# A change to a kernel

A Trainium2 kernel in raw Bass. Each change is traced through the code before it is run; then its result is given, and at the end why.

## The inputs

From the reference program:

~~~python
kernel_name = 'mk_xattn_ffn_d1_seqx_r8_2c07eb'
~~~

The reference program's inputs, by name, type and shape:

~~~text
x: float32 [16, 56, 256]
ctx_512: float32 [16, 1500, 64]
L0_xattn_Wq: float32 [256, 256]
L0_xattn_Wkv_expand: float32 [512, 64]
L0_xattn_Wout: float32 [256, 256]
L0_ffn_w_gate: float32 [1024, 256]
L0_ffn_w_up: float32 [1024, 256]
L0_ffn_w_down: float32 [256, 1024]
~~~

## The kernel

This version passes the check below. Parts that the changes do not touch are left out, as marked.

~~~python
from contextlib import ExitStack
from concourse import mybir
F32, BF16, F16 = mybir.dt.float32, mybir.dt.bfloat16, mybir.dt.float16
ALU = mybir.AluOpType
ACT = mybir.ActivationFunctionType
AX_X = mybir.AxisListType.X
P = 128
EPS = 1e-5
NEG = -3.0e38
MAGIC = 1.5 * 2.0 ** 23
CODED = MAGIC + 0x4600
NT_SLOT0 = 8
GU0 = NT_SLOT0
HT0 = GU0 + 2
DN0 = HT0 + 1
OP_SLOTS = [3, 4, 5, 6, 7, 8, 9]
AMAX_SLOTS = [4, 5, 6, 7, 8, 10, 11]
XQ_SLOTS = [5, 6, 7, 8, 10, 12, 13]
LN1_SLOTS = {-1: [1, 2], 0: [3], 1: [4], 2: [5], 3: [6]}
ABS_SLOTS = {(1, 'vector'): [0], (2, 'scalar'): [1], (3, 'scalar'): [2]}
MEAN_SLOTS = [2, 3, 4]
ROUND_SLOTS = [3, 3, 4, 4, 5, 5]
SIGN_SLOTS = [4, 4, 5, 5, 6, 6]
WARM_PRODUCTS = 9
WARM_MORE = {('wkvT', 1): 3, ('ctxT', 0): 1}
X_PARTS = [(0, 1), (1, 3), (3, 7)]
SYNC_LOADS = ['x0', 'ctx0', 'ctx1', 'x1', 'x2', 'f0', 'wo0', 'f1', 'f2']
ACT_LOADS = ['wkv0', 'ctx2', 'ctx3', 'wq0', 'tables']
K_FIRST, K_REST, K_ALL = (0, 1), (1, 4), (0, 4)
MISC_JOBS = {-1: [('wkvT', 0), ('wkvT', 1), ('ctxT', 0), ('wqT', 0), ('k', 0, K_FIRST, (0, 1)), ('xT', 0), ('q', 0, 1),
                  ('ctxT', 1)],
             0: [('k', 0, K_REST, (0,)), ('k', 1, K_ALL, (0,)), ('k', 0, K_REST, (1,)), ('k', 1, K_ALL, (1,)),
                 ('xT', 1), ('q', 1, 2), ('v', 0), ('v', 2)],
             1: [('xT', 2), ('xT', 3), ('q', 2, 4)],
             2: [('v', 1), ('v', 3)],
             3: [('woT', 0), ('xT', 4), ('xT', 5), ('q', 4, 6)],
             4: [('xT', 6)],
             5: [('q', 6, 8)]}
VECTOR_READS = [('wkvT', 1), ('ctxT', 0), ('k', 0, K_FIRST, (0, 1)), ('k', 0, K_REST, (1,)), ('k', 1, K_ALL, (1,)), ('xT', 1)]
SUB_BEHIND = {0: 2, 1: 2}
KEY_GROUPS = [[(1, 2), (2, 4)], [(0, 2), (2, 4)]]
WIDENINGS = {0: [(0, 0, 0), (0, 1, 0), (0, 0, 1), (0, 1, 1)],
             2: [(1, 0, 0), (1, 1, 0)],
             3: [(1, 0, 1), (1, 1, 1)]}
ROUNDER = [('gpsimd', 'gpsimd'), ('gpsimd', 'gpsimd'), ('gpsimd', 'gpsimd'), ('gpsimd', 'gpsimd'), ('gpsimd', 'gpsimd'),
           ('gpsimd', 'gpsimd'), ('vector', 'gpsimd')]
FINISHER = ['gpsimd', 'gpsimd', 'gpsimd', 'gpsimd', 'gpsimd', 'vector', 'vector']
def xattn_ffn(nc, x, ctx_512, wq, wkv, wout, w_gate, w_up, w_down, out):
    B, S, C = x.shape
    L = ctx_512.shape[2]
    I = w_gate.shape[0]
    HD = 16
    R = 3
    NB = 4
    NH = C // HD
    T = B * S
    NT = T // P
    HALVES = C // P
    NP = B // 2
    PJ = NP // 2
    Q = 64
    RH = Q // HD
    HV = HD + 1
    CT = 2 * 2 * S
    KT = PJ * 2 * S
    VB = 4
    NC8 = I // P
    GC = 512
    NG = I // GC
    HC = GC // P
    WN = I * C
    WF = WN // P
    PIECE = 1024
    NPIECE = WF // PIECE
    SCALE = float(HD) ** -0.5
    assert T % P == 0 and S <= Q and HALVES == 2 and NG == 2 and KT <= 512 and NT == 7 and L == Q and NP == GU0
    SLOTS = DN0 + NT
    OP_AT = {s: t for t, s in enumerate(OP_SLOTS)}
    AMAX_AT = {s: t for t, s in enumerate(AMAX_SLOTS)}
    for slots in (OP_SLOTS, AMAX_SLOTS, MEAN_SLOTS, ROUND_SLOTS, SIGN_SLOTS):
        assert slots == sorted(slots)
    assert len(OP_AT) == len(AMAX_AT) == NT
    DV = 1
    assert [t for s in sorted(LN1_SLOTS) for t in LN1_SLOTS[s]] == list(range(DV, NT)) and max(LN1_SLOTS) <= OP_SLOTS[0]
    K_JOBS = [job for s in sorted(MISC_JOBS) for job in MISC_JOBS[s] if job[0] == "k"]
    Q_JOBS = [job for s in sorted(MISC_JOBS) for job in MISC_JOBS[s] if job[0] == "q"]
    misc = {s: list(MISC_JOBS.get(s, [])) for s in range(-1, SLOTS)}
    for w in range(3):
        misc[MEAN_SLOTS[w]] += [("mean", w)]
    for t in range(NT):
        misc[XQ_SLOTS[t]] += [("xqT", t)]
    def ht_halves(t):
        return [("ht", t, 0), ("ht", t, 1)] if t == NT - 1 else [("ht", t, None)]
    misc_no = {job: n for n, job in enumerate(misc[-1])}
    for s in range(SLOTS):
        at_jobs = [("aT", s - 2)] if 0 <= s - 2 < NP - 1 else []
        tr_jobs = [("tr", s - 1, 0), ("tr", s - 1, 1)] if 0 <= s - 1 < NP else []
        op_jobs = [("op", OP_AT[s])] if s in OP_AT else []
        pv_jobs = [("pv", s - 1)] if 0 <= s - 1 < NP else []
        ht_jobs = ht_halves(s - HT0) if 0 <= s - HT0 < NT else []
        dn_jobs = [("dn", s - DN0)] if 0 <= s - DN0 < NT else []
        at_last = [("aT", NP - 1)] if s == NP else []
        for job in at_jobs + tr_jobs + misc[s] + op_jobs + pv_jobs + at_last + ht_jobs + dn_jobs:
            misc_no[job] = len(misc_no)
    def reader(job):
        return "vector" if job in VECTOR_READS else "scalar"
    with ExitStack() as ctx:
        def sb(name, shape, dt=F32):
            return ctx.enter_context(nc.sbuf_tensor(name, shape, dt))
        def sem(name):
            return ctx.enter_context(nc.semaphore(name))
# ... lines 112 to 118 left out
        xnT = sb("xnT", [P, HALVES, T])
        wqT = sb("wqT", [P, HALVES, C])
        woT = sb("woT", [P, HALVES, C])
        wkvT = sb("wkvT", [P, 2 * C])
        ctxT = sb("ctxT", [P, KT + Q - S])
        kT = sb("kT", [P, 2, HALVES, KT])
        k_wide = sb("k_wide", [P, 2, HALVES, RH, KT])
        qT = sb("qT", [P, HALVES, B, Q])
        v_wide = sb("v_wide", [P, B, NH // 2, 2 * HV])
# ... lines 128 to 136 left out
        causal = sb("causal", [P, S], BF16)
        head_mask = sb("head_mask", [P, 2 * RH])
        parity_mask = sb("parity_mask", [P, 2])
        minus_half = sb("minus_half", [P, 2])
# ... lines 141 to 163 left out
        hT = sb("hT", [P, 2, NC8, P], BF16)
        o_sb = k_wide[:, 0, 0, :, :].rearrange("p h k -> p (h k)").rearrange("p (t c) -> p t c", t=NT)
        g_sb = wf_sb[:, 0, :].rearrange("p (n i) -> p n i", n=2)
        h_int = wf_sb[:, 1, :].rearrange("p (n c i) -> p n c i", n=2, c=NG)
        SC = ctx.enter_context(nc.psum_tensor("sc", [P, 4, 512], F32))
        MI = [ctx.enter_context(nc.psum_tensor(f"bank{i}", [P, 512], F32)) for i in range(NB)]
# ... lines 170 to 183 left out
        veps_first, rstd_first, xn_first = sem("veps_first"), sem("rstd_first"), sem("xn_first")
        kw_ready = [[sem(f"kw_ready{c}{g}") for g in range(len(KEY_GROUPS[c]))] for c in range(2)]
        misc_written = sem("misc_written")
        misc_read = [sem(f"misc_read{i}") for i in range(NB)]
# ... lines 188 to 202 left out
        def rounded(t, c):
            e = ROUNDER[t][c]
            return hint_ready[e, c], sum(ROUNDER[i][c] == e for i in range(t + 1))
        def wait_read(eng, *jobs):
            for bank in range(NB):
                counts = [misc_no[j] // NB + 1 for j in jobs if misc_no[j] % NB == bank]
                if counts:
                    eng.wait_ge(misc_read[bank], max(counts))
        def misc_read_at(job):
            return misc_read[misc_no[job] % NB], misc_no[job] // NB + 1
        def finished(t):
            if FINISHER[t] == "vector":
                return misc_read_at(("dn", t))
            return o_ready, FINISHER[:t + 1].count("gpsimd")
        CONSTS = ["ident", "minus_half", "head_mask", "sel", "causal", "ident_h"]
        def const(eng, name):
            eng.wait_ge(const_ready, CONSTS.index(name) + 1)
        def x_part(t):
            return next(i for i, (a, b) in enumerate(X_PARTS) if a <= t < b)
        def widen(eng, ops, c, hf, g):
            j0, j1 = KEY_GROUPS[c][g]
            cols = slice(2 * S * j0, 2 * S * j1)
            n = 2 * S * (j1 - j0)
            const(eng, "head_mask")
            wait_read(eng, *[job for job in K_JOBS if job[1] == c and job[2][0] <= j0 < job[2][1] and hf in job[3]])
            ops.tensor_tensor(k_wide[:, c, hf, :, cols], kT[:, c, hf, None, cols].to_broadcast([P, RH, n]),
                              head_mask[:, 0:RH, None].to_broadcast([P, RH, n]),
                              ALU.mult).then_inc(kw_ready[c][g], 1)
        x_v = x.rearrange("b s c -> (b s) c").rearrange("(t p) c -> p t c", p=P)
        out_v = out.rearrange("b s c -> (b s) c").rearrange("(t p) c -> p t c", p=P)
        def round_h(eng, ops, engine, t, c):
            if ROUNDER[t][c] != engine:
                return
            eng.wait_ge(r_ready, t + 1)
            if t >= 2:
                eng.wait_ge(misc_written, misc_no[("ht", t - 2, None)] + 1)
            ops.tensor_scalar(h_int[:, t % 2, c, :], h_sb[:, t % 3, GC * c:GC * c + GC], r_tok[:, 1, t:t + 1], CODED,
                              ALU.mult, ALU.add).then_inc(hint_ready[engine, c], 1)
        block = ctx.enter_context(nc.Block())
        def load(eng, name):
            kind, i = (name[:-1], int(name[-1])) if name[-1].isdigit() else (name, 0)
            if kind == "x":
                a, b = X_PARTS[i]
                eng.dma_start(x_sb[:, a:b, :], x_v[:, a:b, :]).then_inc(x_in[i], 16)
            elif kind == "ctx":
                eng.dma_start(ctx_sb[S // 2 * i:S // 2 * i + S // 2, :, :],
                              ctx_512[i::4, 0:S, :].rearrange("b (k e) l -> k b (e l)", e=2)).then_inc(ctx_in, 16)
            elif kind == "wkv":
                eng.dma_start(wkv_sb[:, :, :], wkv.rearrange("(p o) c -> p o c", o=4)).then_inc(wkv_in, 16)
            elif kind == "wq":
                eng.dma_start(wq_sb[:, :, :], wq.rearrange("(o p) c -> p o c", p=P)).then_inc(wq_in, 16)
            elif kind == "wo":
                eng.dma_start(wo_sb[:, :, :], wout.rearrange("(o p) c -> p o c", p=P)).then_inc(wo_in, 16)
            else:
                w = (w_gate, w_up, w_down)[i]
                eng.dma_start(wf_sb[:, i, :].rearrange("p (a c) -> p a c", c=w.shape[1]),
                              w.rearrange("(a p) c -> p a c", p=P)).then_inc(wf_in[i], 16)
        def read_misc(eng, copy, job):
            n = misc_no[job]
            kind, i = job[0], job[1]
            bank = MI[n % NB]
            eng.wait_ge(misc_written, n + 1)
            if kind == "wkvT":
                last = copy(wkvT[:, :].rearrange("l (p o) -> l o p", o=4)[:, 2 * i:2 * i + 2, :],
                            bank[:, 0:2 * P].rearrange("l (o p) -> l o p", o=2))
            elif kind == "ctxT":
                last = copy(ctxT[:, KT // 2 * i:KT // 2 * i + KT // 2].rearrange("l (k e) -> l e k", e=2),
                            bank[:, 0:KT // 2].rearrange("l (e k) -> l e k", e=2))
            elif kind == "k" and job[2] == K_FIRST:
                const(eng, "head_mask")
                for hf in job[3]:
                    last = nc.vector.tensor_tensor(k_wide[:, i, hf, :, 0:2 * S],
                                                   bank[:, None, 2 * S * hf:2 * S * hf + 2 * S].to_broadcast([P, RH, 2 * S]),
                                                   head_mask[:, 0:RH, None].to_broadcast([P, RH, 2 * S]), ALU.mult)
            elif kind == "k":
                (j0, j1), hfs = job[2:]
                width = 2 * S * (j1 - j0)
                last = copy(kT[:, i, hfs[0]:hfs[-1] + 1, 2 * S * j0:2 * S * j1],
                            bank[:, 0:len(hfs) * width].rearrange("p (i k) -> p i k", i=len(hfs)))
            elif kind in ("wqT", "woT"):
                last = copy((wqT if kind == "wqT" else woT)[:, :, :],
                            bank[:, :].rearrange("p (i o) -> p i o", i=HALVES))
            elif kind == "xT":
                last = copy(xnT[:, :, P * i:P * i + P], bank[:, 0:C].rearrange("p (i o) -> p i o", i=HALVES))
            elif kind == "q":
                p0, p1 = job[1:]
                last = copy(qT[:, :, 2 * p0:2 * p1, 0:S],
                            bank[:, 0:2 * CT * (p1 - p0) // 2].rearrange("p (i b q) -> p i b q", i=HALVES, q=S), scale=SCALE)
            elif kind == "v":
                eng.wait_ge(pads_ready, 1)
                for par in range(2):
                    last = copy(v_wide[:, VB * i:VB * i + VB, :, HV * par:HV * par + HD],
                                bank[:, :].rearrange("p (b h d) -> p b h d", b=VB, d=HD),
                                scale=parity_mask[:, par:par + 1])
            elif kind == "mean":
                last = copy(w_scale[:, i:i + 1], bank[:, 0:1], bias=EPS)
            elif kind == "tr":
                if i >= 2:
                    eng.wait_ge(misc_written, misc_no[("pv", i - 2)] + 1)
                n0 = 4 * 2 * S * job[2]
                last = nc.scalar.activation(pT[:, i % 2, n0:n0 + 4 * 2 * S].rearrange("p (m b q) -> p m b q", m=4, b=2),
                                            bank[:, :].rearrange("p (m b q) -> p m b q", m=4, b=2)[:, :, :, 0:S], ACT.Exp)
            elif kind == "aT":
                last = copy(attnT[:, :, 2 * S * i:2 * S * i + 2 * S].rearrange("p i (b q) -> p i b q", b=2),
                            bank[:, 0:C].rearrange("p (i b q) -> p i b q", i=HALVES, b=2)[:, :, :, 0:S])
            elif kind == "xqT":
                codes = bank[:, :].bitcast(F16)[:, 0:C].rearrange("p (i o) -> p i o", i=HALVES)
                last = copy(xqT[:, i, :, :], codes, scale=256.0, bias=-1536.0)
            elif kind == "ht":
                if i >= 2:
                    eng.wait_ge(misc_written, misc_no[("dn", i - 2)] + 1)
                c0, c1 = (0, NC8) if job[2] is None else (HC * job[2], HC * job[2] + HC)
                codes = bank[:, :].bitcast(F16)[:, 0:P * (c1 - c0)]
                last = copy(hT[:, i % 2, c0:c1, :], codes.rearrange("p (c q) -> p c q", q=P), scale=256.0, bias=-1536.0)
            last.then_inc(misc_read[n % NB], 1)
        @block.sync
        def _(sp):
            for name in SYNC_LOADS:
                load(sp, name)
            for w in range(3):
                dst = wT[:, w, :, :, :].rearrange("p a k o -> p (a k) o") if w < 2 else \
                    wdT[:, :, :, :].rearrange("p k c o -> p (k c) o")
                sp.wait_ge(tern_ready, NPIECE * (w + 1))
                sp.dma_start_transpose(dst, tern[:, w, :]).then_inc(wt_in[w], 16)
            for t in range(NT):
                sp.wait_ge(*finished(t))
                sp.dma_start(out_v[:, t, :], o_sb[:, t, :]).then_inc(out_done, 16)
            sp.wait_ge(out_done, 16 * NT)
        @block.gpsimd
        def _(pool):
            def done(ins):
                ins.then_inc(const_ready, 1)
            def diagonal(ap, base, cols):
                return nc.gpsimd.affine_select(out=ap, in_=ap, compare_op=ALU.not_equal, fill=1.0, base=base,
                                               pattern=[[-1, cols]], channel_multiplier=1)
            own = sem("pool_chain")
            n = [0]
            def link(ins):
                n[0] += 1
                ins.then_inc(own, 1)
                pool.wait_ge(own, n[0])
            link(nc.gpsimd.memset(ident[:, :], 0.0))
            done(diagonal(ident[:, :], 0, P))
            done(nc.gpsimd.memset(minus_half[:, :], -0.5))
            link(nc.gpsimd.memset(head_mask[:, :], 1.0))
            link(nc.gpsimd.affine_select(out=head_mask[:, :], in_=head_mask[:, :], compare_op=ALU.is_ge, fill=0.0,
                                         base=0, pattern=[[-HD, 2 * RH]], channel_multiplier=1))
            link(nc.gpsimd.affine_select(out=head_mask[:, :], in_=head_mask[:, :], compare_op=ALU.is_ge, fill=0.0,
                                         base=HD - 1, pattern=[[HD, 2 * RH]], channel_multiplier=-1))
            done(nc.gpsimd.tensor_tensor(head_mask[:, 0:RH], head_mask[:, 0:RH], head_mask[:, RH:2 * RH], ALU.add))
            link(nc.gpsimd.memset(sel[:, :], 0.0))
            link(diagonal(sel[:, :], 0, Q))
# ... lines 355 to 358 left out
            done(nc.gpsimd.affine_select(out=causal[Q:, :], in_=causal[Q:, :], compare_op=ALU.is_ge, fill=NEG,
                                         base=0, pattern=[[-1, S]], channel_multiplier=1))
            const(pool, "causal")
            link(nc.gpsimd.memset(ident_h[:, :], 0.0))
            done(diagonal(ident_h[:, :], 0, P))
            def moments_to_factors(i):
                pool.wait_ge(mv_ready, i + 1)
                nc.gpsimd.tensor_scalar(veps[:, i:i + 1], mv[:, i:i + 1, 1], 1.0, EPS,
                                        ALU.mult, ALU.add).then_inc(veps_ready, 1)
                nc.gpsimd.tensor_scalar(negm[:, i:i + 1], mv[:, i:i + 1, 0], -1.0, 1.0,
                                        ALU.mult, ALU.mult).then_inc(negm_ready, 1)
            def power(i):
                pool.wait_ge(veps_ready, i + 1 - DV)
                nc.gpsimd.tensor_tensor(rstd[:, i:i + 1], veps[:, i:i + 1], minus_half[:, 0:1],
                                        ALU.pow).then_inc(rstd_ready, 1)
            def normalise(i, t, dst, ready):
                pool.wait_ge(negm_ready, i + 1 - DV)
                pool.wait_ge(rstd_ready, i + 1 - DV)
                nc.gpsimd.tensor_scalar(dst, x_sb[:, t, :], negm[:, i:i + 1], rstd[:, i:i + 1],
                                        ALU.add, ALU.mult).then_inc(ready, 1)
            def first_layer_norm(s):
                for t in LN1_SLOTS.get(s, []):
                    moments_to_factors(t)
                    power(t)
                    if t >= 4:
                        pool.wait_ge(misc_written, misc_no[("xT", t - 4)] + 1)
                    normalise(t, t, xn_sb[:, t % 4, :], xn_ready)
            for t in range(DV):
# ... lines 387 to 390 left out
            def widen_k(s):
                for c, hf, g in WIDENINGS.get(s, []):
                    widen(pool, nc.gpsimd, c, hf, g)
            def second_variance(s):
                if s in OP_AT:
                    moments_to_factors(NT + OP_AT[s])
            def second_rstd(s):
                if s in OP_AT:
                    power(NT + OP_AT[s])
            def second_layer_norm(s):
                if s in OP_AT:
                    t = OP_AT[s]
                    if t >= 2:
                        pool.wait_ge(y_amax_ready, t - 1)
                        pool.wait_ge(yint_ready, t - 1)
                    normalise(NT + t, t, y_sb[:, t % 2, :], yn_ready)
            def round_tokens(s):
                if s in AMAX_AT:
                    t = AMAX_AT[s]
                    pool.wait_ge(y_ready, t + 1)
                    if t >= 2:
                        pool.wait_ge(misc_written, misc_no[("xqT", t - 2)] + 1)
                    nc.gpsimd.tensor_scalar(y_int[:, t % 2, :], y_sb[:, t % 2, :], r_tok[:, 0, t:t + 1], CODED,
                                            ALU.mult, ALU.add).then_inc(yint_ready, 1)
            def round_weights(s):
                for i in range(3 * NPIECE):
                    if s == ROUND_SLOTS[i]:
                        w, c = divmod(i, NPIECE)
                        pool.wait_ge(w_inv_ready, w + 1)
                        piece = wf_sb[:, w, PIECE * c:PIECE * c + PIECE]
                        nc.gpsimd.tensor_scalar(piece, piece, w_inv[:, w:w + 1], MAGIC, ALU.mult,
                                                ALU.add).then_inc(w_int_ready, 1)
            def round_gated(s, c):
                t = s - GU0
                if 0 <= t < NT:
                    round_h(pool, nc.gpsimd, "gpsimd", t, c)
            def add_residual(s):
                t = s - DN0
                if 0 <= t < NT and FINISHER[t] != "vector":
                    wait_read(pool, ("dn", t))
                    nc.gpsimd.tensor_tensor(o_sb[:, t, :], o_sb[:, t, :], x_sb[:, t, :],
                                            ALU.add).then_inc(o_ready, 1)
# ... lines 433 to 449 left out
        def _(act):
            def load_tables(function):
                nc.scalar.activation(table_out[:, :], table_in[:, :], function)
            for name in ACT_LOADS:
# ... lines 454 to 456 left out
                else:
                    load(act, name)
            def copy(dst, src, scale=1.0, bias=0.0):
                return nc.scalar.activation(dst, src, ACT.Copy, scale=scale, bias=bias)
            for job in misc[-1]:
                if reader(job) == "scalar":
                    read_misc(act, copy, job)
            def read_misc_banks(s, first, last):
                jobs = [job for job in misc[s] if reader(job) == "scalar"]
                for job in jobs[first:last]:
                    read_misc(act, copy, job)
            def read_attention(u):
                if 0 <= u < NP:
                    read_misc(act, copy, ("aT", u))
            def exponentials(s):
                u = s - 1
                if 0 <= u < NP:
                    read_misc(act, copy, ("tr", u, 0))
                    read_misc(act, copy, ("tr", u, 1))
                if u == NP - 1:
                    load_tables(ACT.Silu)
            def sum_magnitudes(s):
                for w in ABS_SLOTS.get((s, "scalar"), []):
                    act.wait_ge(wf_in[w], 16)
                    nc.scalar.activation(tern[:, w, :], wf_sb[:, w, :], ACT.Abs,
                                         accum_out=asum[:, w:w + 1]).then_inc(asum_ready[w], 1)
            def ternary_signs(s):
                for i in range(3 * NPIECE):
                    if s == SIGN_SLOTS[i]:
                        act.wait_ge(w_int_ready, i + 1)
                        w, c = divmod(i, NPIECE)
                        cols = slice(PIECE * c, PIECE * c + PIECE)
                        nc.scalar.activation(tern[:, w, cols], wf_sb[:, w, cols], ACT.Sign,
                                             bias=minus_magic[:, :]).then_inc(tern_ready, 1)
            def silu_gate(s, c):
                t = s - GU0
                if 0 <= t < NT:
                    act.wait_ge(gu_scale_ready, t + 1)
                    j = 4 * t + 2 * c
                    act.wait_ge(gu_written, j + 1)
                    if t >= 2:
                        act.wait_ge(h_ready, NG * (t - 2) + c + 1)
                    nc.scalar.activation(g_sb[:, t % 2, GC * c:GC * c + GC], SC[:, j % 4, :], ACT.Silu,
                                         scale=s_out[:, 0, t:t + 1]).then_inc(silu_ready, 1)
            def read_gated(s):
                if 0 <= s - HT0 < NT:
                    read_misc(act, copy, ht_halves(s - HT0)[0])
            def scale_down_product(s):
                t = s - DN0
                if 0 <= t < NT and FINISHER[t] != "vector":
                    n = misc_no[("dn", t)]
                    act.wait_ge(misc_written, n + 1)
                    act.wait_ge(dn_scale_ready, t + 1)
                    nc.scalar.activation(o_sb[:, t, :], MI[n % NB][:, 0:C], ACT.Copy,
                                         scale=s_out[:, 2, t:t + 1]).then_inc(misc_read[n % NB], 1)
            for s in range(NT_SLOT0):
                read_attention(s - 2)
                exponentials(s)
                read_misc_banks(s, 0, None)
                ternary_signs(s)
                sum_magnitudes(s)
            for s in range(NT_SLOT0, SLOTS):
                if s == NT_SLOT0:
                    read_attention(s - 2)
                exponentials(s)
                read_misc_banks(s, 0, None)
                silu_gate(s, 0)
                if s == NT_SLOT0:
# ... lines 525 to 529 left out
        def _(dve):
            def copy(dst, src, scale=None, bias=None):
                if bias is not None:
                    return nc.vector.tensor_scalar(dst, src, 1.0 if scale is None else scale, bias, ALU.mult, ALU.add)
                if scale is not None:
                    return nc.vector.tensor_scalar(dst, src, scale, 1.0, ALU.mult, ALU.mult)
                return nc.vector.tensor_copy(dst, src)
            nc.vector.memset(table_in[:, :], 0.0).then_inc(table_in_ready, 1)
# ... lines 538 to 544 left out
            nc.vector.memset(qT[:, :, :, S:], 0.0)
            nc.vector.memset(ctxT[:, KT:], 0.0)
            nc.vector.memset(pT[:, :, NH // 2 * 2 * S:], 1.0)
            nc.vector.memset(shifted[:, :, :, S:], NEG).then_inc(pads_ready, 1)
            def ln1_moments(first, last):
                for t in range(first, last):
                    dve.wait_ge(x_in[x_part(t)], 16)
                    nc.vector.bn_stats(stats[:, t, :], x_sb[:, t, :]).then_inc(stats_ready, 1)
                for t in range(first, last):
                    dve.wait_ge(stats_ready, t + 1)
                    nc.vector.bn_aggr(mv[:, t, :], stats[:, t, :]).then_inc(mv_ready, 1)
            def scores_of(u):
                b = 2 * (u % 2)
                return SC[:, b:b + 2, 0:2 * CT].rearrange("p r (h k) -> p r h k", k=S)
            for t in range(DV):
                ln1_moments(t, t + 1)
                dve.wait_ge(mv_ready, t + 1)
                nc.vector.tensor_scalar(veps[:, t:t + 1], mv[:, t, 1:2], 1.0, EPS,
                                        ALU.mult, ALU.add).then_inc(veps_first, 1)
            for t in range(DV):
                dve.wait_ge(rstd_first, t + 1)
                nc.vector.tensor_scalar(xn_sb[:, t, :], x_sb[:, t, :], mv[:, t, 0:1], rstd[:, t:t + 1],
                                        ALU.subtract, ALU.mult).then_inc(xn_first, 1)
            for job in misc[-1]:
                if reader(job) == "vector":
                    read_misc(dve, copy, job)
            nc.vector.memset(mean_w[:, :], 1.0 / WN).then_inc(pads_ready, 1)
            for t in LN1_SLOTS[-1]:
                ln1_moments(t, t + 1)
            def read_misc_banks(s, first, last):
                jobs = [job for job in misc[s] if reader(job) == "vector"]
                for job in jobs[first:last]:
                    read_misc(dve, copy, job)
            def sum_magnitudes(s):
                for w in ABS_SLOTS.get((s, "vector"), []):
                    dve.wait_ge(wf_in[w], 16)
                    nc.vector.tensor_reduce(asum[:, w:w + 1], wf_sb[:, w, :], axis=AX_X, op=ALU.add,
                                            apply_absolute_value=True).then_inc(asum_ready[w], 1)
            def score_maxima(s):
                u = s
                if u < NP:
                    dve.wait_ge(scores_written, u + 1)
                    nc.vector.tensor_reduce(mx[:, u % R, :].rearrange("p (r h) -> p r h", r=2), scores_of(u), axis=AX_X,
                                            op=ALU.max).then_inc(max_ready, 1)
            def subtract_maxima(s):
                u = s
                if u < NP:
                    dve.wait_ge(max_ready, u + 1)
                    if u >= R:
                        dve.wait_ge(misc_written, misc_no[("tr", u - R, 1)] + 1)
                    nc.vector.tensor_tensor(shifted[:, u % R, :, 0:S].rearrange("p (r h) k -> p r h k", r=2),
                                            scores_of(u),
                                            mx[:, u % R, :].rearrange("p (r h) -> p r h", r=2)[:, :, :, None]
                                            .to_broadcast([P, 2, NH // 2, S]),
                                            ALU.subtract).then_inc(sub_ready, 1)
            def divide_by_sums(u):
                if 0 <= u < NP:
                    n = misc_no[("pv", u)]
                    sums = MI[n % NB][:, 0:NH * HV].rearrange("p (h d) -> p h d", h=NH)
                    dve.wait_ge(misc_written, n + 1)
                    nc.vector.reciprocal(rden[:, u % 2, :, None], sums[:, :, HD:HV]).then_inc(rden_ready, 1)
                    dve.wait_ge(rden_ready, u + 1)
                    if u >= 2:
                        dve.wait_ge(misc_written, misc_no[("aT", u - 2)] + 1)
                    nc.vector.tensor_tensor(attn[:, u % 2, :].rearrange("p (h d) -> p h d", h=NH), sums[:, :, 0:HD],
                                            rden[:, u % 2, :, None].to_broadcast([P, NH, HD]),
                                            ALU.mult).then_inc(misc_read[n % NB], 1)
            def first_moments(s):
                for t in LN1_SLOTS.get(s, []):
                    ln1_moments(t, t + 1)
            def add_attention(s):
                if s in OP_AT:
                    t = OP_AT[s]
                    n = misc_no[("op", t)]
                    dve.wait_ge(misc_written, n + 1)
                    nc.vector.tensor_tensor(x_sb[:, t, :], MI[n % NB][:, 0:C], x_sb[:, t, :],
                                            ALU.add).then_inc(misc_read[n % NB], 1)
            def second_stats(s):
                if s in OP_AT:
                    t = OP_AT[s]
                    wait_read(dve, ("op", t))
                    nc.vector.bn_stats(stats[:, NT + t, :], x_sb[:, t, :]).then_inc(stats_ready, 1)
            def second_moments(s):
                if s in OP_AT:
                    t = OP_AT[s]
                    dve.wait_ge(stats_ready, NT + t + 1)
                    nc.vector.bn_aggr(mv[:, NT + t, :], stats[:, NT + t, :]).then_inc(mv_ready, 1)
            def token_maxima(s):
                if s in AMAX_AT:
                    t = AMAX_AT[s]
                    dve.wait_ge(yn_ready, t + 1)
                    nc.vector.tensor_reduce(amax[:, 0, t:t + 1], y_sb[:, t % 2, :], axis=AX_X, op=ALU.max,
                                            apply_absolute_value=True).then_inc(y_amax_ready, 1)
            def token_scales(s):
                if s in AMAX_AT:
                    t = AMAX_AT[s]
                    dve.wait_ge(y_amax_ready, t + 1)
                    nc.vector.tensor_scalar(s_tok[:, 0, t:t + 1], amax[:, 0, t:t + 1], 1.0 / 127.0, EPS,
                                            ALU.mult, ALU.add).then_inc(y_scale_ready, 1)
            def invert_token_scales(s):
                if s in AMAX_AT:
                    t = AMAX_AT[s]
                    dve.wait_ge(y_scale_ready, t + 1)
                    nc.vector.reciprocal(r_tok[:, 0, t:t + 1], s_tok[:, 0, t:t + 1]).then_inc(y_ready, 1)
            def gate_up_scales(s):
                if s in AMAX_AT:
                    t = AMAX_AT[s]
                    dve.wait_ge(y_scale_ready, t + 1)
                    wait_read(dve, ("mean", 0), ("mean", 1))
                    nc.vector.tensor_tensor(s_out[:, 0:2, t], w_scale[:, 0:2], s_tok[:, 0, t:t + 1].to_broadcast([P, 2]),
                                            ALU.mult).then_inc(gu_scale_ready, 1)
            def invert_weight_scale(s):
                for w in range(3):
                    if s == MEAN_SLOTS[w]:
                        wait_read(dve, ("mean", w))
                        nc.vector.reciprocal(w_inv[:, w:w + 1], w_scale[:, w:w + 1]).then_inc(w_inv_ready, 1)
            def gate_times_up(s, c):
                t = s - GU0
                if 0 <= t < NT:
                    j = 4 * t + 2 * c + 1
                    cols = slice(GC * c, GC * c + GC)
                    dve.wait_ge(gu_written, j + 1)
                    dve.wait_ge(silu_ready, NG * t + c + 1)
                    if t >= 3:
                        dve.wait_ge(*rounded(t - 3, c))
                    nc.vector.scalar_tensor_tensor(h_sb[:, t % 3, cols], SC[:, j % 4, :], s_out[:, 1, t:t + 1],
                                                   g_sb[:, t % 2, cols], ALU.mult, ALU.mult).then_inc(h_ready, 1)
            def gated_maxima(s):
                t = s - GU0
                if 0 <= t < NT:
                    dve.wait_ge(h_ready, NG * (t + 1))
                    nc.vector.tensor_reduce(amax[:, 1, t:t + 1], h_sb[:, t % 3, :], axis=AX_X, op=ALU.max,
                                            apply_absolute_value=True).then_inc(h_amax_ready, 1)
            def gated_scales(s):
                t = s - GU0
                if 0 <= t < NT:
                    dve.wait_ge(h_amax_ready, t + 1)
                    nc.vector.tensor_scalar(s_tok[:, 1, t:t + 1], amax[:, 1, t:t + 1], 1.0 / 127.0, EPS,
                                            ALU.mult, ALU.add).then_inc(h_scale_ready, 1)
            def invert_gated_scales(s):
                t = s - GU0
                if 0 <= t < NT:
                    dve.wait_ge(h_scale_ready, t + 1)
                    nc.vector.reciprocal(r_tok[:, 1, t:t + 1], s_tok[:, 1, t:t + 1]).then_inc(r_ready, 1)
                    wait_read(dve, ("mean", 2))
                    nc.vector.tensor_tensor(s_out[:, 2, t:t + 1], s_tok[:, 1, t:t + 1], w_scale[:, 2:3],
                                            ALU.mult).then_inc(dn_scale_ready, 1)
            def round_gated(s, c):
                t = s - GU0
                if 0 <= t < NT:
                    round_h(dve, nc.vector, "vector", t, c)
            def read_last_gated(s):
                if s - HT0 == NT - 1:
                    read_misc(dve, copy, ("ht", NT - 1, 1))
            def add_down_product(s):
                t = s - DN0
                if 0 <= t < NT:
                    if FINISHER[t] != "vector":
                        return
                    n = misc_no[("dn", t)]
                    dve.wait_ge(misc_written, n + 1)
                    dve.wait_ge(dn_scale_ready, t + 1)
                    nc.vector.scalar_tensor_tensor(o_sb[:, t, :], MI[n % NB][:, 0:C], s_out[:, 2, t:t + 1],
                                                   x_sb[:, t, :], ALU.mult, ALU.add).then_inc(misc_read[n % NB], 1)
            for s in range(NT_SLOT0):
                divide_by_sums(s - 2)
# ... lines 711 to 713 left out
                subtract_maxima(s)
                read_misc_banks(s, SUB_BEHIND.get(s, 0), None)
                first_moments(s)
                sum_magnitudes(s)
# ... lines 718 to 724 left out
            for s in range(NT_SLOT0, SLOTS):
# ... lines 726 to 733 left out
                second_moments(s)
                read_misc_banks(s, 0, None)
                if s == NT_SLOT0:
                    divide_by_sums(s - 1)
# ... lines 738 to 747 left out
        def _(pe):
            def mm(*a, **k):
                return nc.tensor.matmul(*a, **k)
            def take_bank(job):
                n = misc_no[job]
                if n >= NB:
                    pe.wait_ge(misc_read[n % NB], n // NB)
                return MI[n % NB]
            def write_values(i):
                jobs = [("v", i), ("v", i + 2)]
                assert misc_no[jobs[1]] == misc_no[jobs[0]] + 1
                wait_read(pe, ("wkvT", 0), ("wkvT", 1), ("ctxT", 0), ("ctxT", 1))
                pe.wait_ge(pads_ready, 1)
                both = [take_bank(job) for job in jobs]
                wv = wkvT[:, C:2 * C].rearrange("l (h e d) -> l e h d", e=2, d=HD)
                for b in range(VB):
                    c0 = S * (VB * i + b)
                    for half in range(2):
                        rows = slice(Q * half, Q * half + Q)
                        for par in range(2):
                            last = mm(both[half][Q * par:Q * par + Q, P * b:P * b + P], ctxT[rows, c0:c0 + Q],
                                      wv[rows, par, :, :], start=True, stop=True)
                            if b == VB - 1 and par == 1:
                                last.then_inc(misc_written, 1)
            def write_misc(job):
# ... lines 773 to 777 left out
                bank = take_bank(job)
                if kind == "wkvT":
                    const(pe, "ident")
                    pe.wait_ge(wkv_in, 16)
                    for o in range(2):
                        for c in range(2):
                            last = mm(bank[Q * c:Q * c + Q, P * o:P * o + P], wkv_sb[:, 2 * i + o, :], ident[:, :],
                                      start=True, stop=True)
                elif kind == "ctxT":
                    pe.wait_ge(ctx_in, 64)
                    for e in range(2):
                        for c in range(2):
                            last = mm(bank[Q * c:Q * c + Q, 2 * S * e:2 * S * e + 2 * S],
                                      ctx_sb[:, 2 * c + i, L * e:L * e + L], ident[0:2 * S, 0:2 * S], start=True, stop=True)
                elif kind == "k":
                    rows = slice(Q * i, Q * i + Q)
                    (j0, j1), hfs = job[2:]
                    n = 2 * S * (j1 - j0)
                    wait_read(pe, ("wkvT", 0), ("wkvT", 1), ("ctxT", 0), *[("ctxT", 1)] * (j1 > 2))
                    for k, hf in enumerate(hfs):
                        last = mm(bank[:, n * k:n * k + n], wkvT[rows, P * hf:P * hf + P],
                                  ctxT[rows, 2 * S * j0:2 * S * j1], start=True, stop=True)
                elif kind in ("wqT", "woT"):
                    pe.wait_ge(wq_in if kind == "wqT" else wo_in, 16)
                    w = wq_sb if kind == "wqT" else wo_sb
                    for a in range(HALVES):
                        for o in range(HALVES):
                            last = nc.tensor.transpose(bank[:, C * a + P * o:C * a + P * o + P],
                                                       w[:, o, P * a:P * a + P], ident[:, :])
                elif kind == "xT":
                    if i < DV:
                        pe.wait_ge(xn_first, i + 1)
                    else:
                        pe.wait_ge(xn_ready, i + 1 - DV)
                    for a in range(HALVES):
                        last = nc.tensor.transpose(bank[:, P * a:P * a + P], xn_sb[:, i % 4, P * a:P * a + P],
                                                   ident[:, :])
                elif kind == "q":
                    p0, p1 = job[1:]
                    n = 2 * S * (p1 - p0)
                    t = (2 * S * p1 - 1) // P
                    wait_read(pe, ("wqT", 0), *[("xT", n) for n in range(t + 1)])
                    for o in range(HALVES):
                        for a in range(HALVES):
                            last = mm(bank[:, n * o:n * o + n], wqT[:, a, P * o:P * o + P],
                                      xnT[:, a, 2 * S * p0:2 * S * p1], start=(a == 0), stop=(a == HALVES - 1))
                elif kind == "mean":
                    pe.wait_ge(pads_ready, 2)
                    pe.wait_ge(asum_ready[i], 1)
                    last = mm(bank[:, 0:1], mean_w[:, :], asum[:, i:i + 1], start=True, stop=True)
                elif kind == "xqT":
                    pe.wait_ge(yint_ready, i + 1)
                    const(pe, "ident_h")
                    codes = y_int[:, i % 2, :].bitcast(F16)
                    for a in range(HALVES):
                        last = nc.tensor.transpose(bank[:, :].bitcast(F16)[:, P * a:P * a + P],
                                                   codes[:, 2 * P * a:2 * P * a + 2 * P:2], ident_h[:, :])
                last.then_inc(misc_written, 1)
            def scores(s):
                u = s
                if u >= NP:
                    return
                c, j = divmod(u, PJ)
                b = 2 * (u % 2)
                if u >= 2:
                    pe.wait_ge(sub_ready, u - 1)
                if u == 0:
                    const(pe, "causal")
                    pe.wait_ge(pads_ready, 1)
                wait_read(pe, *[job for job in Q_JOBS if job[1] == u])
                if u == 0:
                    wait_read(pe, ("k", 0, K_FIRST, (0, 1)))
                for g, (j0, _) in enumerate(KEY_GROUPS[c]):
                    if j0 == j:
                        pe.wait_ge(kw_ready[c][g], HALVES)
                for r in range(2):
                    rows = slice(Q * r, Q * r + Q)
                    for par in range(2):
                        out_ = SC[Q * par:Q * par + Q, b + r, 0:2 * CT].rearrange("p (h k) -> p h k", k=S)
                        mm(out_, sel[rows, :], causal[rows, None, :].to_broadcast([Q, 2 * RH, S]), start=True, stop=False)
                for hf in range(HALVES):
                    for r in range(2):
                        rows = slice(Q * r, Q * r + Q)
                        for par in range(2):
                            c0 = S * (2 * j + par)
                            out_ = SC[Q * par:Q * par + Q, b + r, CT * hf:CT * hf + CT]
                            last = mm(out_.rearrange("p (h k) -> p h k", k=S), qT[rows, hf, 2 * u + par, :],
                                      k_wide[rows, c, hf, :, c0:c0 + S], start=False, stop=(hf == HALVES - 1))
                last.then_inc(scores_written, 1)
            def transpose_scores(s):
                u = s - 1
                if 0 <= u < NP:
                    pe.wait_ge(sub_ready, u + 1)
                    for r in range(2):
                        bank = take_bank(("tr", u, r))
                        for m in range(4):
                            h0 = 2 * RH * r + 2 * m
                            last = nc.tensor.transpose(bank[:, P * m:P * m + P],
                                                       shifted[:, u % R, h0:h0 + 2, :].rearrange("p h k -> p (h k)"),
                                                       ident[:, :])
                        last.then_inc(misc_written, 1)
            def products_with_v(s):
                u = s - 1
                if 0 <= u < NP:
                    bank = take_bank(("pv", u))
                    wait_read(pe, ("tr", u, 0), ("tr", u, 1), ("v", u // 2))
                    for m in range(NH // 2):
                        r, hf, e = m // 4, m % 4 // 2, m % 2
                        jp = 4 * hf + 2 * r + e
                        for par in range(2):
                            c0 = 2 * S * m + S * par
                            last = mm(bank[Q * par:Q * par + Q, 2 * HV * jp:2 * HV * jp + 2 * HV], pT[:, u % 2, c0:c0 + Q],
                                      v_wide[:, 2 * u + par, jp, :], start=True, stop=True)
                    last.then_inc(misc_written, 1)
            def transpose_attention(u):
                if 0 <= u < NP:
                    bank = take_bank(("aT", u))
                    wait_read(pe, ("pv", u))
                    for a in range(HALVES):
                        last = nc.tensor.transpose(bank[:, P * a:P * a + P], attn[:, u % 2, P * a:P * a + P], ident[:, :])
                    last.then_inc(misc_written, 1)
            def gate_up(s, c):
                t = s - GU0
                if 0 <= t < NT:
                    for w in range(2):
                        j = 4 * t + 2 * c + w
                        if j == 0:
                            pe.wait_ge(sub_ready, NP)
                            pe.wait_ge(wt_in[0], 16)
                            pe.wait_ge(wt_in[1], 16)
                        if j >= 4:
                            pe.wait_ge((silu_ready, h_ready)[w], (j - 4) // 2 + 1)
                        if c == 0 and w == 0:
                            wait_read(pe, ("xqT", t))
                        for a in range(HALVES):
                            last = mm(SC[:, j % 4, :], xqT[:, t, a, :], wT[:, w, HC * c:HC * c + HC, a, :],
                                      start=(a == 0), stop=(a == HALVES - 1))
                        last.then_inc(gu_written, 1)
            def warm_up(n):
                for _ in range(n):
                    mm(SC[:, 3, :], warm[:, 0:P], warm[:, :], start=True, stop=True)
# ... lines 919 to 923 left out
            def misc_products(s):
                for job in misc[s]:
                    write_misc(job)
            def output_projection(s):
                if s in OP_AT:
                    t = OP_AT[s]
                    need = (P * (t + 1) - 1) // (2 * S)
                    bank = take_bank(("op", t))
                    wait_read(pe, ("woT", 0), *[("aT", u) for u in range(need + 1)])
                    for a in range(HALVES):
                        last = mm(bank[:, 0:C], attnT[:, a, P * t:P * t + P], woT[:, a, :],
                                  start=(a == 0), stop=(a == HALVES - 1))
                    last.then_inc(misc_written, 1)
# ... lines 937 to 951 left out
            def down_projection(s):
                t = s - DN0
                if 0 <= t < NT:
                    bank = take_bank(("dn", t))
                    if t == 0:
                        pe.wait_ge(wt_in[2], 16)
                    for c in range(NC8):
                        if c % HC == 0 and c // HC < len(ht_halves(t)):
                            wait_read(pe, ht_halves(t)[c // HC])
                        last = mm(bank[:, 0:C], hT[:, t % 2, c, :], wdT[:, :, c, :],
                                  start=(c == 0), stop=(c == NC8 - 1))
                    last.then_inc(misc_written, 1)
# ... lines 964 to 983 left out
_INS = ["x", "ctx_512", "L0_xattn_Wq", "L0_xattn_Wkv_expand", "L0_xattn_Wout",
        "L0_ffn_w_gate", "L0_ffn_w_up", "L0_ffn_w_down"]
_OUTS = [((16, 56, 256), "float32")]
def kernel(**inputs):
# ... lines 988 to 993 left out
    for name in _INS:
        a = _np.ascontiguousarray(inputs[name])
        arrays[f"in_{name}_dram"] = a
        args.append(nc.dram_tensor(f"in_{name}_dram", a.shape, _mybir.dt.from_np(a.dtype), kind="ExternalInput").ap())
    for i, (shape, dtype) in enumerate(_OUTS):
        dt = _mybir.dt.from_np(_np.dtype(dtype))
        args.append(nc.dram_tensor(f"out_{i}_dram", shape, dt, kind="ExternalOutput").ap())
# ... lines 1001 to 1004 left out
~~~

## The check

Each version is built for the chip and then run in the instruction-level simulator with its race detector on. The run must end, and the outputs must be finite and agree with the reference within bounds. A version can fail by a data race, a semaphore race, a deadlock, NaN or inf, wrong values, a read of memory that it has not written, or a refusal by the build. The simulator fills memory that was never written with NaN and refuses most reads of bytes that still belong to an earlier tile.

## Change 1, to the kernel above

~~~diff
--- before.py
+++ after.py
@@ -27,20 +27,12 @@
 SYNC_LOADS = ['x0', 'ctx0', 'ctx1', 'x1', 'x2', 'f0', 'wo0', 'f1', 'f2']
 ACT_LOADS = ['wkv0', 'ctx2', 'ctx3', 'wq0', 'tables']
 K_FIRST, K_REST, K_ALL = (0, 1), (1, 4), (0, 4)
-MISC_JOBS = {-1: [('wkvT', 0), ('wkvT', 1), ('ctxT', 0), ('wqT', 0), ('k', 0, K_FIRST, (0, 1)), ('xT', 0), ('q', 0, 1),
-                  ('ctxT', 1)],
-             0: [('k', 0, K_REST, (0,)), ('k', 1, K_ALL, (0,)), ('k', 0, K_REST, (1,)), ('k', 1, K_ALL, (1,)),
-                 ('xT', 1), ('q', 1, 2), ('v', 0), ('v', 2)],
-             1: [('xT', 2), ('xT', 3), ('q', 2, 4)],
-             2: [('v', 1), ('v', 3)],
-             3: [('woT', 0), ('xT', 4), ('xT', 5), ('q', 4, 6)],
-             4: [('xT', 6)],
-             5: [('q', 6, 8)]}
-VECTOR_READS = [('wkvT', 1), ('ctxT', 0), ('k', 0, K_FIRST, (0, 1)), ('k', 0, K_REST, (1,)), ('k', 1, K_ALL, (1,)), ('xT', 1)]
+MISC_JOBS = {-1: [("wkvT", 0), ("wkvT", 1), ("ctxT", 0), ("wqT", 0), ("k", 0, K_FIRST, (0, 1)), ("xT", 0), ("q", 0, 1), ("ctxT", 1)], 0: [("k", 0, K_REST, (0,)), ("k", 1, K_ALL, (0,)), ("k", 0, K_REST, (1,)), ("k", 1, K_ALL, (1,)), ("xT", 1), ("q", 1, 2), ("v", 0), ("v", 2)], 1: [("xT", 2), ("xT", 3), ("q", 2, 4)], 2: [("v", 1), ("v", 3)], 3: [("woT", 0), ("xT", 4), ("xT", 5), ("q", 4, 6)], 4: [("xT", 6)], 5: [("q", 6, 8)]}
+VECTOR_READS = [('wkvT', 1), ('ctxT', 0), ('k', 0, K_FIRST, (0, 1)),('k', 0, K_REST, (1,))]
 SUB_BEHIND = {0: 2, 1: 2}
-KEY_GROUPS = [[(1, 2), (2, 4)], [(0, 2), (2, 4)]]
-WIDENINGS = {0: [(0, 0, 0), (0, 1, 0), (0, 0, 1), (0, 1, 1)],
-             2: [(1, 0, 0), (1, 1, 0)],
+WIDE = [('k', 0, K_FIRST, (0, 1)), ('k', 0, K_REST, (0,)), ('k', 0, K_REST, (1,))]
+KEY_GROUPS = [[], [(0, 2), (2, 4)]]
+WIDENINGS = {2: [(1, 0, 0), (1, 1, 0)],
              3: [(1, 0, 1), (1, 1, 1)]}
 ROUNDER = [('gpsimd', 'gpsimd'), ('gpsimd', 'gpsimd'), ('gpsimd', 'gpsimd'), ('gpsimd', 'gpsimd'), ('gpsimd', 'gpsimd'),
            ('gpsimd', 'gpsimd'), ('vector', 'gpsimd')]
@@ -268,12 +260,20 @@
             elif kind == "ctxT":
                 last = copy(ctxT[:, KT // 2 * i:KT // 2 * i + KT // 2].rearrange("l (k e) -> l e k", e=2),
                             bank[:, 0:KT // 2].rearrange("l (e k) -> l e k", e=2))
-            elif kind == "k" and job[2] == K_FIRST:
+            elif kind == "k" and job in WIDE and reader(job) == "scalar":
                 const(eng, "head_mask")
+                (j0, j1), (hf,) = job[2:]
+                for h in range(RH):
+                    last = nc.scalar.activation(k_wide[:, i, hf, h, 2 * S * j0:2 * S * j1], bank[:, 0:2 * S * (j1 - j0)],
+                                                ACT.Copy, scale=head_mask[:, h:h + 1])
+            elif kind == "k" and job in WIDE:
+                const(eng, "head_mask")
+                (j0, j1), hfs = job[2:]
+                n = 2 * S * (j1 - j0)
                 for hf in job[3]:
-                    last = nc.vector.tensor_tensor(k_wide[:, i, hf, :, 0:2 * S],
-                                                   bank[:, None, 2 * S * hf:2 * S * hf + 2 * S].to_broadcast([P, RH, 2 * S]),
-                                                   head_mask[:, 0:RH, None].to_broadcast([P, RH, 2 * S]), ALU.mult)
+                    last = nc.vector.tensor_tensor(k_wide[:, i, hf, :, 2 * S * j0:2 * S * j1],
+                                                   bank[:, None, n * (hf - hfs[0]):n * (hf - hfs[0]) + n].to_broadcast([P, RH, n]),
+                                                   head_mask[:, 0:RH, None].to_broadcast([P, RH, n]), ALU.mult)
             elif kind == "k":
                 (j0, j1), hfs = job[2:]
                 width = 2 * S * (j1 - j0)
@@ -845,11 +845,10 @@
                     const(pe, "causal")
                     pe.wait_ge(pads_ready, 1)
                 wait_read(pe, *[job for job in Q_JOBS if job[1] == u])
-                if u == 0:
-                    wait_read(pe, ("k", 0, K_FIRST, (0, 1)))
+                wait_read(pe, *[job for job in WIDE if job[1] == c and job[2][0] <= j < job[2][1]])
                 for g, (j0, _) in enumerate(KEY_GROUPS[c]):
                     if j0 == j:
-                        pe.wait_ge(kw_ready[c][g], HALVES)
+                        pe.wait_ge(kw_ready[c][g], sum(cg == (c, g) for ws in WIDENINGS.values() for cg in [(w[0], w[2]) for w in ws]))
                 for r in range(2):
                     rows = slice(Q * r, Q * r + Q)
                     for par in range(2):
~~~

### Trace

1. The diff, hunk by hunk.
 - `MISC_JOBS`: rewritten on one line, with the same entries in the same order.
 - `VECTOR_READS`: loses `('k', 1, K_ALL, (1,))` and `('xT', 1)`, which move to the scalar reader (buffers `kT`, `xnT`; semaphores `misc_read`).
 - `WIDE` is new, `KEY_GROUPS[0]` becomes empty, and `WIDENINGS` loses slot 0 (`k_wide[:, 0]`, `kw_ready`).
 - `read_misc`: a scalar branch with four activations into `k_wide`, and a vector branch generalised from `K_FIRST` to any `WIDE` job. The vector branch adds a local `n`.
 - `scores`: the wait on the `k` job is generalised, and the `kw_ready` count is computed.

2. Sizes and job numbers. S=56, C=256, RH=4, PJ=4, KT=448, NB=4. Slot -1 numbers wkvT0=0, wkvT1=1, ctxT0=2, wqT0=3, k first=4, xT0=5, q(0,1)=6, ctxT1=7. Slot 0 has no tr, aT or pv job, so its misc list follows at once: `('k',0,K_REST,(0,))`=8, `('k',1,K_ALL,(0,))`=9, `('k',0,K_REST,(1,))`=10, `('k',1,K_ALL,(1,))`=11, xT1=12, q(1,2)=13, v0=14, v2=15. The bank is the number mod 4.

3. Moved readers. Jobs 11 and 12 are now read on ScalarE in list order: 8, 9, 11, 12, 13, 14, 15. Could ScalarE block on itself? Job 12 needs the read of 8 for its bank, 13 needs the read of 9 and the read of xT1 (12), and 15 needs the read of 11. Each precedes its dependant in the ScalarE order. `xn_ready` for xT1 comes from GpSimd, fed by VectorE's moments after its slot -1 reads, with no dependence shown on ScalarE's slot 0 reads. This order alone closes. `SUB_BEHIND[0] = 2` now slices a list of one job, which is harmless.

4. Scalar branch, job 8. `(j0, j1), (hf,) = job[2:]` unpacks (1,4) and (0,). For h=0..3 it reads `bank[:, 0:336]` and writes `k_wide[:, 0, 0, h, 112:448]`. PE wrote n=2*56*3=336 columns at k=0, so all are written. The scale `head_mask[:, h:h+1]` is a [P,1] operand, a form ACTIVATE accepts for its scale. `const(eng, "head_mask")` waits for `const_ready` ≥ 3, after GpSimd's final mask add. The branch does not touch `n`, so its last activation increments `misc_read[8 % 4]`, bank 0. This one is sound.

5. Vector branch, operands. For job 4, `n = 112`, and the slices are 0:112 and 112:224, as before. For job 10, hfs=(1,), `n = 336`, hf - hfs[0] = 0, so it reads bank columns 0:336 and writes `k_wide[:, 0, 1, :, 112:448]`. Together with step 4, all four heads, both halves and all 448 key columns are covered. `bank = MI[n % NB]` was taken before the branch, so the read itself uses bank 2 for job 10.

6. Does the new local `n` reach anything after the branch? `read_misc` opens with `n = misc_no[job]`, and all branches end in `last.then_inc(misc_read[n % NB], 1)`. The new line `n = 2 * S * (j1 - j0)` overwrites the job number before that. For job 4, 112 % 4 = 0 and the true bank is 4 % 4 = 0, so the increment is right by coincidence. For job 10, 336 % 4 = 0 while the true bank is 10 % 4 = 2. The increment for job 10 therefore goes to `misc_read[0]`, and `misc_read[2]` never receives it.

7. Follow `misc_read[2]`. Its increments come from job 2 (ctxT0), then job 6 (q(0,1)), giving 2. Job 10 should give 3. `take_bank` for job 14 does `pe.wait_ge(misc_read[2], 14 // 4)`, that is ≥ 3. The next legitimate increment is the read of job 14, which waits for `misc_written` ≥ 15 and so for PE to write job 14. PE waits on a read that follows its own write. Any later bank-2 job is also written by PE after 14, and no printed line supplies another increment. The new wait in `scores(1)` asks `wait_read` for jobs 8 and 10, so `misc_read[0]` ≥ 3 and `misc_read[2]` ≥ 3; it meets the same shortage. Whichever PE reaches first, it stops for ever. The main PE loop is left out, but it only decides which of the two waits is hit.

8. Follow `misc_read[0]`, which gains an extra count. After jobs 0 and 4 it is 2. The next increments are job 8 on ScalarE and the misplaced one of job 10 on VectorE; nothing orders these two. PE's wait before job 12 is ≥ 3, which either can meet. If VectorE were first, PE could overwrite bank 0 while ScalarE still reads job 8. ScalarE does four activations for job 8, while VectorE's place for job 10 relative to `score_maxima(0)` is in omitted lines, so the winner is not fixed.

9. The q job 13 waits for xT0 and xT1: t=(224-1)//128=1, and `misc_read[0]` ≥ 12//4+1 = 4. Jobs 0, 4, 8 and the stray increment already make 4, before ScalarE has copied job 12 into `xnT[:, :, 128:256]`. PE could then read unwritten columns of `xnT` (112 to 223 are used). If ScalarE copies first, no harm follows from that read. This is a possible data or semaphore race.

10. Remaining places. `wait_read` with no jobs for c=1 emits nothing. `kw_ready[1][g]` expects `sum(...)` = 2: slot 2 gives (1,0),(1,0), slot 3 gives (1,1),(1,1), matching the two widenings per group. `widen` for c=1 waits for jobs 9 and 11, both read into `kT[:, 1]`. `kT[:, 0]` is no longer written, and no printed line reads it after the slot 0 widenings are removed. `o_sb` over `k_wide[:, 0, 0]` is written after the down projections, which follow the scores on PE.

11. Weighing. The misdirected increment of job 10 is the one fault. It has two faces: an extra count on bank 0, whose harm depends on the order of ScalarE and VectorE (a semaphore race or early read that the detector could report first), and a missing count on bank 2, which stops PE on every schedule before job 14 or in `scores(1)`. The certain one ranks first, so a hang is forecast, with a semaphore race as the nearest alternative.

Verdict before the run: it deadlocks (chance of passing: 2 in 100).

### Result

The version failed with a semaphore race.

~~~text
SemaphoreRace: PE (I-1053) waits for semaphore $132 misc_read0 >= 3, which can be met by Activation (I-351) (incremented it to 3) and also by DVE (I-623) (incremented it to 4): on hardware the wait may pass after either.
~~~

## Trying a fix

Step 6 found this fault and step 8 its race on bank 0. The Activation increment to 3 fits job 8; the DVE increment to 4 fits job 10's stray one, sent to misc_read0 by 336 % 4. The repair preserves the job number in `n`.

~~~diff
--- before.py
+++ after.py
@@ -270,9 +270,10 @@
                 const(eng, "head_mask")
                 (j0, j1), hfs = job[2:]
-                n = 2 * S * (j1 - j0)
+                width = 2 * S * (j1 - j0)
                 for hf in job[3]:
+                    k0 = width * (hf - hfs[0])
                     last = nc.vector.tensor_tensor(k_wide[:, i, hf, :, 2 * S * j0:2 * S * j1],
-                                                   bank[:, None, n * (hf - hfs[0]):n * (hf - hfs[0]) + n].to_broadcast([P, RH, n]),
-                                                   head_mask[:, 0:RH, None].to_broadcast([P, RH, n]), ALU.mult)
+                                                   bank[:, None, k0:k0 + width].to_broadcast([P, RH, width]),
+                                                   head_mask[:, 0:RH, None].to_broadcast([P, RH, width]), ALU.mult)
             elif kind == "k":
                 (j0, j1), hfs = job[2:]
~~~

With `width` as the local, `n` stays 10 and job 10 increments `misc_read[2]` to 3, which releases job 14 and `scores(1)`. On bank 0, job 12's write waits for job 8 and its read makes 4. Operand ranges are unchanged, and no semaphore or buffer is added. The moved reads follow list order on each engine. The remaining risk is a second fault in the left-out slot order, hidden until now; it weighs little. Chance of passing: 91 in 100.

The patched version passed the check.

The pass confirms that with the job number kept in `n` no ambiguous wait remains and the run ends; the patched version was not run on a chip. The patch cures the fault. It renames a local, adds the local `k0`, adds no wait and gives up no part of the change. The `n = 2 * S * (j1 - j0)` in `write_misc` needs no mending, because its tail increments `misc_written` without using `n`.

## Why change 1 failed

The deciding rule comes from the code: the tail `last.then_inc(misc_read[n % NB], 1)` is shared by every branch of `read_misc`, so `n` must still hold `misc_no[job]` there. Before the change the `K_FIRST` branch wrote its widths out as `2 * S`, and the plain `k` branch named its own `width`, so neither touched `n`.

The failing program would harm a chip (not run): bank 2 lacks a count, so PE hangs. If VectorE came first, PE could write bank 0 while ScalarE reads it, which the Trainium skill's PSUM page calls a collision.

The trace in hindsight. Step 11 went wrong, not the tracing. Steps 6 to 8 hold, but step 11 ranked the hang first because it is "the certain one". It made the harm of the extra count depend on which engine wins. The message objects that either increment can meet the wait, even though ScalarE came first in that run: the stray increment is ordered neither after PE's wait nor after job 8's increment, which the wait counted.

The printed order also settles which comes first. Job 12, waiting on `misc_read[0]`, precedes job 14, waiting on `misc_read[2]`, in `MISC_JOBS`. In `scores(1)`, `for bank in range(NB)` waits on bank 0 before bank 2. Both routes to a starved wait of step 7 therefore pass a bank 0 wait first.

The hang of step 7 is real in the failing code but later (not run). The patched version has neither it nor the early read of step 9, since its counts land on the right banks.

To carry over. When a branch of a shared reader is generalised, check that no new local reuses a name the common tail needs, such as `n` in `misc_read[n % NB]`. When a stray increment both adds to one semaphore and starves another, follow the waits in program order: an ambiguous wait that comes before the starved one can be reported first, as here.
